# A change to a kernel

A Trainium2 kernel in raw Bass. Each change is traced through the code before it is run; then its result is given, and at the end why.

## The inputs

From the reference program:

~~~python
kernel_name = 'mk_perceiver_d1_seqx_r4_b5f116'
~~~

The reference program's inputs, by name, type and shape:

~~~text
x: float32 [2, 256, 256]
ctx_1024: float32 [2, 4096, 256]
mask_1x1xSxS2_bk0: bool [1, 1, 256, 4096]
L0_xattn_wq: float32 [256, 256]
L0_xattn_wk: float32 [256, 256]
L0_xattn_wv: float32 [256, 256]
L0_xattn_wo: float32 [256, 256]
L0_attn_Wq: float32 [256, 256]
L0_attn_bq: float32 [256]
L0_attn_Wk: float32 [256, 256]
L0_attn_bk: float32 [256]
L0_attn_Wv: float32 [256, 256]
L0_attn_bv: float32 [256]
L0_ffn_gate_w: float32 [256, 8]
L0_ffn_gate_up_w: float32 [8, 256, 1024]
L0_ffn_down_w: float32 [8, 512, 256]
~~~

## The kernel

This version passes the check below. Parts that the changes do not touch are left out, as marked.

~~~python
from contextlib import ExitStack
import concourse.bass as bass
from concourse import mybir
F32 = mybir.dt.float32
F32R = mybir.dt.float32r
BF16 = mybir.dt.bfloat16
I32 = mybir.dt.int32
U8 = mybir.dt.uint8
ALU = mybir.AluOpType
ACT = mybir.ActivationFunctionType
AX = mybir.AxisListType.X
P = 128
B, Q, E, S = 2, 256, 256, 4096
H, D = 16, 16
NH = B * H
T = B * Q // P
KIN = E // P
CK = 512
NC = S // CK
KT = S // P
UNITS = 8
UK = S // UNITS
UT = UK // P
PAIRS = NH // 2
PAIR_STEPS = 2 * UNITS
STEPS = PAIRS * PAIR_STEPS
GROUP = 16
NE, F = 8, 512
FT = F // P
PARTS = 2
MAX_ROW = 2 * D
ROWS = 3 * D + 2
GROUP_ROWS = 64
KEY_ROWS = ((0, 0), (D, 1), (MAX_ROW + 2, 0))
QUERY_ROWS = ((0, 0), (D, 0), (MAX_ROW + 2, 1))
LOADS = 2 * len(KEY_ROWS) * 16
LEAD_B = 5
LEAD_A = LEAD_B + PAIR_STEPS + 7
PE_UNITS = (1, 3, 5, 7)
POOL_UNITS = (0, 2, 4, 6)
PE_SLICE, POOL_SLICE = (len(units) * UT * Q // NC for units in (PE_UNITS, POOL_UNITS))
HALVES = 5
CHUNKS = B * NC
LAST_ODD = 11
BESIDE = {9: 1, 10: 3, 11: 3, 12: 3, 13: 4, 14: 4, 15: 4}
EARLY = sum(BESIDE.values())
HALF_STEPS = PAIR_STEPS // 2
HALF_KEYS = S // 2
QSLOTS = 4
PROBS = 7
RING = 3
BIG = 3.0e38
EPS = 1e-5
def k_buffer(c):
    return 1 if c % 2 and c <= LAST_ODD else 0
def k_uses(c):
    return sum(k_buffer(d) == k_buffer(c) for d in range(c))
def early_steps(c):
    first = sum(n for d, n in BESIDE.items() if d < c)
    return range(first, first + BESIDE.get(c, 0))
def unit_of(step):
    unit = step % PAIR_STEPS // 2
    return unit ^ (step % 2)
def head_of(step):
    return 2 * (step // PAIR_STEPS) + step % 2
def pool_units(step):
    return sum(unit_of(g) in POOL_UNITS for g in range(step + 1))
def rows_due(step):
    pair, last = divmod(step + LEAD_B + 1, PAIR_STEPS)
    return pair if last == 0 and 0 <= pair < PAIRS else None
def fold_due(step):
    pair = step // PAIR_STEPS - 1
    return pair if step % PAIR_STEPS == 1 and pair >= 0 else None
def ring_order():
    order = []
    for s in range(-LEAD_A, STEPS):
        if rows_due(s) is not None:
            order.append(("rows", rows_due(s), 0))
        if fold_due(s) is not None:
            order.append(("fold", fold_due(s), 0))
        if 0 <= s + LEAD_B < STEPS:
            order += [("scores", s + LEAD_B, 0), ("scores", s + LEAD_B, 1)]
    return order + [("fold", PAIRS - 1, 0)]
JOBS = ring_order()
TURN = {job: r for r, job in enumerate(JOBS)}
def perceiver_block(nc, x, ctx_in, mask_q, mask_k, wq, wk, wv, wo, sq, bq, sk, bk, sv, bv, gate_w, up_w, down_w, out):
    k_parts = nc.dram_tensor("k_parts", (PARTS, NH, D, S), F32, kind="Internal").ap()
    q_parts = nc.dram_tensor("q_parts", (PARTS, NH, D, Q), F32, kind="Internal").ap()
    with ExitStack() as ctx:
        def sb(name, shape, dt=F32):
            return ctx.enter_context(nc.sbuf_tensor(name, shape, dt))
        def sem(name):
            return ctx.enter_context(nc.semaphore(name))
        V = sb("V", [P, NH, KT, D + 1])
        qst = sb("qst", [P, QSLOTS, Q], F32R)
        xs = sb("xs", [P, T, E])
        xn = sb("xn", [P, T, E])
        xnT = sb("xnT", [P, KIN, B * Q])
        w_q = sb("w_q", [P, KIN, E])
        w_o = sb("w_o", [P, KIN, E])
        O = sb("O", [P, NH, Q // P, D + 1])
        norm = sb("norm", [P, NH, Q // P])
        any_kept = sb("any_kept", [P, NH, Q // P])
        neg_max = sb("neg_max", [P, NH, Q // P])
        neg_parts = sb("neg_parts", [P, 2, 2 * Q // P, 2])
        unit_max = sb("unit_max", [P, 2, 2 * Q // P, UNITS // 2])
        ident = sb("ident", [P, P])
        ident_bf = sb("ident_bf", [P, P], BF16)
        fold = sb("fold", [P, 32])
        stats = sb("stats", [P, T, 6])
        mean_var = sb("mean_var", [P, T, 2])
        var_eps = sb("var_eps", [P, T])
        rstd = sb("rstd", [P, T])
        neg_half = sb("neg_half", [P, T])
        bias_qk = sb("bias_qk", [P, 2, KIN])
        bias_v = sb("bias_v", [1, E])
        ones_row = sb("ones_row", [1, P])
        group_bias = sb("group_bias", [P, P // GROUP, GROUP])
        w_g = sb("w_g", [P, KIN, NE])
        rank = sb("rank", [P, NE])
        lg = sb("lg", [P, 8, T, NE])
        tk = sb("tk", [P, 8, T])
        wgt = sb("wgt", [P, NE, T])
        with ExitStack() as phase:
            def of_phase(name, shape, dt=F32):
                return phase.enter_context(nc.sbuf_tensor(name, shape, dt))
# ... lines 127 to 135 left out
        with ExitStack() as phase:
            def of_phase(name, shape, dt=F32):
                return phase.enter_context(nc.sbuf_tensor(name, shape, dt))
# ... lines 139 to 144 left out
        def probs(g):
            slot = g % PROBS
            return probs_main[:, slot, :] if slot < PROBS - 1 else xn[:].rearrange("p t e -> p (t e)")
        def kst(half):
            slot = half % HALVES
            return kst_first[:, :] if slot == 0 else kst_late[:, slot - 1, :]
        with ExitStack() as phase:
            def of_phase(name, shape, dt=F32):
                return phase.enter_context(nc.sbuf_tensor(name, shape, dt))
# ... lines 154 to 168 left out
        oT = w_q[:].rearrange("p a n -> p (a n)")
        unused = xnT[:].bitcast(BF16).rearrange("p a t -> p (a t)")
        up_sb = V_flat[:, 0:2 * KIN * 2 * F].rearrange("p (s a n) -> p s a n", s=2, a=KIN)
        down_sb = V_flat[:, 4096:4096 + 2 * FT * E].rearrange("p (s a n) -> p s a n", s=2, a=FT)
        self_w = V_flat[:, 6144:6144 + 3 * KIN * E].rearrange("p (w a n) -> p w a n", w=3, a=KIN)
        at = half
# ... lines 175 to 184 left out
        ps_a = ctx.enter_context(nc.psum_tensor("ps_a", [P, 2, 1024], F32))
        ring = ctx.enter_context(nc.psum_tensor("ring", [P, RING, 512], F32))
        ps_v = ctx.enter_context(nc.psum_tensor("ps_v", [P, 512], F32))
        BANK = [ps_a[:, 0, 0:512], ps_a[:, 0, 512:1024], ps_a[:, 1, 0:512], ps_a[:, 1, 512:1024],
# ... lines 189 to 199 left out
        pool_consts, v_ones, consts = (sem(n) for n in ("pool_consts", "v_ones", "consts"))
# ... lines 201 to 203 left out
        xnT_ps, xnT_ready = (sem(n) for n in ("xnT_ps", "xnT_ready"))
# ... lines 205 to 211 left out
        a_ps, a_max, max_ready, neg_high, neg_ready = (sem(n) for n in (
            "a_ps", "a_max", "max_ready", "neg_high", "neg_ready"))
# ... lines 214 to 226 left out
        K_BANK, V_BANK = (ring[:, 0, :], ring[:, 1, :]), (ring[:, 2, :], ps_v[:, :])
        def projected(t):
            return BANK[t][:, E:2 * E] if t < T // 2 else BANK[4 + t][:, 0:E]
        @block.sync
        def _(sp):
# ... lines 232 to 244 left out
            def serve_chunk(c):
                b, j = c // NC, k_buffer(c)
                if c < CHUNKS - 2:
                    sp.wait_ge(ctx_split, c + 1)
                    sp.dma_start(ctx_raw[:, c % 2], ctx_in[c + 2]).then_inc(ctx_in_s[c % 2], 16)
                for e in range(2):
                    sp.wait_ge(kl_ready[e], c + 1)
                    rows = k_parts[:, b * H + e * 8:b * H + e * 8 + 8].rearrange("a h d k -> (h d) a k")
                    keys = slice(c % NC * CK, (c % NC + 1) * CK)
                    sp.dma_start(rows[:, :, keys], kp[j][:, e].bitcast(F32)).then_inc(k_out[j][e], 16)
            def load_keys(half):
                pair, at = half // 2, half % 2 * HALF_KEYS
                for side in range(2):
                    n, base = 2 * pair + side, GROUP_ROWS * side
                    keys = slice(at, at + HALF_KEYS)
                    for row, part in KEY_ROWS:
                        sp.dma_start(kst(half)[base + row:base + row + D, :].bitcast(F32),
                                     k_parts[part, n, :, keys]).then_inc(stack_in[half % HALVES], 16)
            def load_queries(pair):
                slot = pair % QSLOTS
                for side in range(2):
                    n, base = 2 * pair + side, GROUP_ROWS * side
                    for row, part in QUERY_ROWS:
                        sp.dma_start(qst[base + row:base + row + D, slot, :].bitcast(F32),
                                     q_parts[part, n]).then_inc(q_in[slot], 16)
            def serve_q():
                for e in range(KIN):
                    sp.wait_ge(q_split, e + 1)
                    for a in range(PARTS):
                        to = q_parts[a].rearrange("(b h) d q -> (h d) b q", b=B)[e * P:(e + 1) * P]
                        sp.dma_start(to, qp[:, a, e, :].bitcast(F32).rearrange("p (b q) -> p b q", b=B)).then_inc(q_out, 16)
            def batch_stored():
                for j in range(2):
                    for e in range(2):
                        sp.wait_ge(k_out[j][e], 16 * NC // 2)
# ... lines 280 to 302 left out
            def load_up(e, s):
                sp.dma_start(up_sb[:, s], up_w[e]).then_inc(up_in[s], 16)
            def load_down(e, s):
                sp.dma_start(down_sb[:, s], down_w[e].rearrange("(a p) n -> p a n", p=P)).then_inc(down_in[s], 16)
            for half in range(HALVES, 2 * PAIRS):
                last = HALF_STEPS * (half - HALVES + 1) - 1
                sp.wait_ge(ring_full, TURN["scores", last, 1] + 1)
                load_keys(half)
                if half % 2 == 0 and half // 2 >= QSLOTS:
                    load_queries(half // 2)
                late = (last + 1 - STEPS // 2) // HALF_STEPS - 2
# ... lines 314 to 321 left out
                        sp.dma_start(self_w[:, m], w).then_inc(self_in, 16)
            with sp.Fori(0, NE // 2 - 1) as i:
                for s in range(2):
                    e = sp.snap(i * 2 + (s + 2))
                    sp.wait_ge(up_split, i * 2 + (s + 1))
                    load_up(e, s)
                    sp.wait_ge(down_split, i * 2 + (s + 1))
                    load_down(e, s)
            sp.wait_ge(summed, NE * T + 1)
            sp.dma_start(out.rearrange("(t p) e -> p t e", p=P), xs[:]).then_inc(out_done, 16)
            sp.wait_ge(out_done, 16)
        @block.gpsimd
        def _(pool):
            pool.memset(neg_half[:], -0.5).then_inc(pool_consts, 1)
            pool.memset(ident[:], 0.0).then_inc(pool_consts, 1)
            pool.memset(fold[:], 0.0).then_inc(pool_consts, 1)
            pool.memset(group_bias[:], 0.0).then_inc(pool_consts, 1)
            pool.wait_ge(pool_consts, 4)
            pool.affine_select(out=ident[:], in_=ident[:], compare_op=ALU.not_equal, fill=1.0, base=0,
                               pattern=[[-1, P]], channel_multiplier=1).then_inc(consts, 1)
            def rstds(n):
                pool.wait_ge(var_ready, n + 1)
                pool.tensor_tensor(rstd[:], var_eps[:], neg_half[:], ALU.pow).then_inc(rstd_ready, 1)
            pool.wait_ge(consts, 1)
            for side in range(2):
                rows = slice(GROUP_ROWS * side + MAX_ROW, GROUP_ROWS * side + MAX_ROW + 2)
                pool.memset(kst_first[rows, :].bitcast(F32), 1.0).then_inc(ones_set, 1)
                pool.memset(qst[rows, :, :].bitcast(F32), 0.0).then_inc(pool_consts, 1)
            pool.wait_ge(pool_consts, 6)
            pool.sem_inc(max_rows_clear, 1)
            pool.memset(V[:, 0:H, :, D:D + 1], 1.0).then_inc(v_ones, 1)
            rstds(0)
            def low_chunk(c):
                pool.wait_ge(ctx_high_ready, c + 1)
                pool.tensor_tensor(ctx_low[:, c % 2], ctx_raw[:, c % 2], ctx_high[:, c % 2].bitcast(F32),
                                   ALU.subtract).then_inc(ctx_split, 1)
            pool.wait_ge(ctx_split, 2)
            for c in range(2, 6):
                low_chunk(c)
            for g in range(4):
                pool.affine_select(out=fold[:], in_=fold[:], compare_op=ALU.not_equal, fill=1.0, base=-32 * g,
                                   pattern=[[-1, 32]], channel_multiplier=1).then_inc(pool_consts, 1)
                pool.wait_ge(pool_consts, 7 + g)
            pool.affine_select(out=group_bias[:], in_=group_bias[:], compare_op=ALU.is_ge, fill=-BIG, base=0,
                               pattern=[[-GROUP, P // GROUP], [0, GROUP]], channel_multiplier=1).then_inc(pool_consts, 1)
            pool.wait_ge(pool_consts, 11)
            pool.affine_select(out=group_bias[:], in_=group_bias[:], compare_op=ALU.is_ge, fill=-BIG, base=GROUP - 1,
                               pattern=[[GROUP, P // GROUP], [0, GROUP]], channel_multiplier=-1).then_inc(consts, 1)
            pool.wait_ge(consts, 3)
            def set_ones(slot):
                for side in range(2):
                    rows = slice(GROUP_ROWS * side + MAX_ROW, GROUP_ROWS * side + MAX_ROW + 2)
                    pool.memset(kst(slot)[rows, :].bitcast(F32), 1.0).then_inc(ones_set, 1)
                pool.wait_ge(ones_set, 2 * (slot + 1))
            for c in range(6, 9):
                low_chunk(c)
            pool.wait_ge(ctx_split, 9)
            pool.wait_ge(q_out, 16 * PARTS * KIN)
            set_ones(1)
            for c in range(9, 11):
                low_chunk(c)
# ... lines 383 to 390 left out
            for e in range(2):
                pool.wait_ge(k_out[1][e], 16 * k_uses(LAST_ODD) + 16)
            set_ones(2)
            for c in range(14, CHUNKS):
                low_chunk(c)
            pool.wait_ge(v_ps, 2 * CHUNKS)
            for slot in range(3, HALVES):
                set_ones(slot)
            def mask_unit(g):
                pool.wait_ge(ring_done, TURN["scores", g, 1] + 1)
                tile = probs(g)
                keep = mask_int[:, POOL_UNITS.index(unit_of(g))].rearrange("p k q -> p (k q)")
                pool.tensor_tensor(tile.bitcast(I32), tile.bitcast(I32), keep, ALU.mult).then_inc(pool_masked, 1)
            def split_max(pair):
                pool.wait_ge(max_ready, pair + 1)
                heads = neg_max[:, 2 * pair:2 * pair + 2, :].rearrange("p n t -> p (n t)")
                high, low = neg_parts[:, pair % 2, :, 0], neg_parts[:, pair % 2, :, 1]
                pool.tensor_copy(high.bitcast(F32R), heads).then_inc(neg_high, 1)
                pool.wait_ge(neg_high, pair + 1)
                pool.tensor_tensor(low.bitcast(F32R), heads, high, ALU.subtract).then_inc(neg_ready, 1)
            def clear_max_rows(pair):
                pool.wait_ge(ring_full, TURN["scores", PAIR_STEPS * (pair + 1) - 1, 1] + 1)
                pool.wait_ge(pool_masked, pool_units(PAIR_STEPS * (pair + 1) + 1))
                for side in range(2):
                    rows = slice(GROUP_ROWS * side + MAX_ROW, GROUP_ROWS * side + MAX_ROW + 2)
                    pool.memset(qst[rows, pair % QSLOTS, :].bitcast(F32), 0.0).then_inc(max_rows_clear, 1)
                pool.wait_ge(max_rows_clear, 2 * pair + 3)
            split_max(0)
            for g in range(STEPS):
                pair, i = divmod(g, PAIR_STEPS)
                if unit_of(g) in POOL_UNITS:
                    mask_unit(g)
                if i == 1 and 1 <= pair <= PAIRS - QSLOTS:
                    clear_max_rows(pair - 1)
                if i == 9 and pair + 1 < PAIRS:
                    split_max(pair + 1)
            rstds(1)
            def low_weights(base, e):
                s = e % 2
                pool.wait_ge(up_high_ready, base + (e + 1))
                pool.tensor_tensor(up_low[:, s], up_sb[:, s], up_high[:, s].bitcast(F32),
                                   ALU.subtract).then_inc(up_split, 1)
                pool.wait_ge(down_high_ready, base + (e + 1))
                pool.tensor_tensor(down_low[:, s], down_sb[:, s], down_high[:, s].bitcast(F32),
                                   ALU.subtract).then_inc(down_split, 1)
            pool.wait_ge(xn_ready, 2 * T)
            low_weights(0, 0)
            rstds(2)
            pool.wait_ge(xnT_split, T)
            low_weights(0, 1)
            with pool.Fori(0, NE // 2 - 1) as i:
                for j in range(2):
                    low_weights(i * 2, j + 2)
        @block.scalar
        def _(act):
            act.wait_ge(consts, 1)
            act.activation(ident_bf[:], ident[:], ACT.Copy).then_inc(consts, 1)
            def high_chunk(c):
                j = c % 2
                act.wait_ge(ctx_in_s[j], 16 * (c // 2 + 1))
                if c >= 2:
                    act.wait_ge(v_ps, 2 * (c - 1))
                act.activation(ctx_high[:, j], ctx_raw[:, j], ACT.Copy).then_inc(ctx_high_ready, 1)
            def store_kv(c):
                b, j = c // NC, k_buffer(c)
                for e in range(2):
                    if k_uses(c):
                        act.wait_ge(k_out[j][e], 16 * k_uses(c))
                    act.wait_ge(k_ps, 2 * c + e + 1)
                    act.activation(kp[j][:, e, 0, :], K_BANK[e], ACT.Copy).then_inc(kh_ready, 1)
                if b == 0:
                    act.wait_ge(mask_k_in, 16)
                    part = slice(c * POOL_SLICE, (c + 1) * POOL_SLICE)
                    raw = slice(part.start + len(PE_UNITS) * UT * Q, part.stop + len(PE_UNITS) * UT * Q)
                    act.activation(mask_int_flat[:, part], raw_k_flat[:, raw], ACT.Copy).then_inc(masks_ready, 1)
                if c == NC:
                    act.wait_ge(masks_ready, 3 * NC)
                for v in range(2):
                    act.wait_ge(v_ps, 2 * c + v + 1)
                    tiles = c % NC * (CK // P) + 2 * v
                    act.activation(V[:, b * H:(b + 1) * H, tiles:tiles + 2, 0:D],
                                   V_BANK[v].rearrange("p (k h d) -> p h k d", k=2, h=H),
                                   ACT.Copy).then_inc(v_stored[v], 1)
                if c < CHUNKS - 2:
                    high_chunk(c + 2)
            for w, arrived in enumerate((wk_in, wv_in)):
                act.wait_ge(arrived, 16)
                act.activation(w_high[:, w], w_raw[:, w], ACT.Copy).then_inc(w_high_ready, 1)
                high_chunk(w)
            def turn_x():
                for k in range(T // 2):
                    act.wait_ge(xnT_ps, 2 * (k + 1))
                    act.activation(xnT[:, :, k * 2 * P:(k + 1) * 2 * P].rearrange("p a (t q) -> p t a q", t=2),
                                   BANK[k].rearrange("p (t a q) -> p t a q", t=2, a=KIN), ACT.Copy).then_inc(xnT_ready, 2)
            def high_q():
                for e in range(KIN):
                    act.wait_ge(q_ps, e + 1)
                    act.activation(qp[:, 0, e, :], BANK[2 + e], ACT.Copy, scale=float(D) ** -0.5).then_inc(q_high, 1)
            for c in range(CHUNKS):
                store_kv(c)
# ... lines 491 to 494 left out
            def copy_xnT(n):
                for t in range(T):
                    act.wait_ge(xnT_ps, T * n + t + 1)
                    act.activation(xnT[:, :, t * P:(t + 1) * P],
                                   BANK[t][:, 0:E].rearrange("p (a q) -> p a q", a=KIN), ACT.Copy).then_inc(xnT_ready, 1)
            def copy_aT(first, last):
                for t in range(first, last):
                    act.wait_ge(aT_ps, t + 1)
                    act.activation(aT[:, t, :], BANK[t][:, 0:E], ACT.Copy).then_inc(aT_ready, 1)
            def exp_half(g, c):
                act.wait_ge(ring_full, TURN["scores", g, c] + 1)
                if c == 0 and g >= PROBS:
                    act.wait_ge(pv_done, g - PROBS + 1)
                act.activation(probs(g)[:, c * 512:(c + 1) * 512], ring[:, TURN["scores", g, c] % RING, :],
                               ACT.Exp).then_inc(ring_done, 1)
            def copy_rows(pair):
                turn = TURN["rows", pair, 0]
                act.wait_ge(ring_full, turn + 1)
                for side in range(2):
                    rows = slice(GROUP_ROWS * side + MAX_ROW, GROUP_ROWS * side + MAX_ROW + 2)
                    ins = act.activation(qst[rows, pair % QSLOTS, :], ring[rows, turn % RING, 0:Q], ACT.Copy)
                ins.then_inc(ring_done, 1)
            def copy_oT(pair):
                act.wait_ge(pv_done, PAIR_STEPS * (pair + 1))
                act.activation(oT[:], ps_v[:, :], ACT.Copy).then_inc(oT_ready, 1)
            def store_o(pair):
                turn = TURN["fold", pair, 0]
                act.wait_ge(ring_full, turn + 1)
                act.activation(O[:, 2 * pair:2 * pair + 2, :, :].rearrange("p n t d -> p (n t d)"),
                               ring[:, turn % RING, 0:4 * (D + 1)], ACT.Copy).then_inc(ring_done, 1)
            for e in range(2):
                act.wait_ge(k_out[0][e], 16 * k_uses(CHUNKS - 1) + 16)
            for kind, n, c in JOBS[:-1]:
# ... lines 528 to 531 left out
                else:
                    exp_half(n, c)
                    done = n - LEAD_B + 1
                    if c == 0 and done > 0 and done % PAIR_STEPS == 0:
                        copy_oT(done // PAIR_STEPS - 1)
            copy_oT(PAIRS - 1)
            store_o(PAIRS - 1)
            def high_up(base, e):
                s = e % 2
                act.wait_ge(up_in[s], base * 8 + 16 * (e // 2 + 1))
                if e >= 2:
                    act.wait_ge(up_ps, base * FT + FT * (e - 1))
                act.activation(up_high[:, s], up_sb[:, s], ACT.Copy).then_inc(up_high_ready, 1)
            def high_down(base, e):
                s = e % 2
                act.wait_ge(down_in[s], base * 8 + 16 * (e // 2 + 1))
                if e >= 2:
                    act.wait_ge(down_ps, base * T + T * (e - 1))
                act.activation(down_high[:, s], down_sb[:, s], ACT.Copy).then_inc(down_high_ready, 1)
            copy_aT(0, T // 2)
            copy_aT(T // 2, T)
# ... lines 553 to 556 left out
            for m, to in enumerate((q2T, k2T)):
                for e in range(KIN):
                    act.wait_ge(qk2_ps, 2 * m + e + 1)
                    act.activation(to[:, e, :], BANK[4 + 2 * m + e], ACT.Identity,
                                   bias=bias_qk[:, m, e:e + 1]).then_inc(qk2_ready, 1)
            for t in range(T):
                act.wait_ge(s2_ready, t + 1)
                act.activation(p2[:, t, :], s2[:, t, :], ACT.Exp, bias=tk[:, 1, t:t + 1],
                               accum_out=tk[:, 2, t:t + 1]).then_inc(p2_ready, 1)
            for t in range(T):
                act.wait_ge(p2T_ps, t + 1)
                act.activation(p2T[:, t, :], BANK[t][:, 256:384], ACT.Copy).then_inc(p2T_ready, 1)
            high_up(0, 1)
            high_down(0, 1)
            for t in range(T):
                act.wait_ge(xnT_ps, 2 * T + t + 1)
                at = slice(t * P, (t + 1) * P)
                act.activation(xnT[:, :, at], BANK[4 + t][:, 0:E].rearrange("p (a q) -> p a q", a=KIN),
                               ACT.Copy).then_inc(xnT_ready, 1)
                act.wait_ge(xnT_ready, 2 * T + t + 1)
                act.activation(xnT_high[:, :, at], xnT[:, :, at], ACT.Copy).then_inc(xnT_high_ready, 1)
            act.wait_ge(gate_sub, 1)
            act.activation(lg[:, 1], lg[:, 0], ACT.Exp).then_inc(gate_exp, 1)
            def gates(base, e):
                for f in range(FT):
                    act.wait_ge(up_ps, base * FT + (FT * e + f + 1))
                    act.activation(silu[:, f % 2, :], BANK[2 * (f % 2)], ACT.Silu).then_inc(silu_ready, 1)
                    act.wait_ge(hid_ready, base * FT + (FT * e + f + 1))
                    act.activation(hid_high[:, e % 2, f, :], hid[:, f % 2, :], ACT.Copy).then_inc(hid_high_ready, 1)
            gates(0, 0)
            with act.Fori(0, NE // 2 - 1) as i:
                for j in range(2):
                    high_up(i * 2, j + 2)
# ... lines 590 to 593 left out
        def _(dve):
            count = [0]
            def link(ins):
                count[0] += 1
                ins.then_inc(dve_own, 1)
                dve.wait_ge(dve_own, count[0])
            def mark(ins):
                count[0] += 1
                ins.then_inc(dve_own, 1)
            def tile_stats(first, last, update=None):
                done = {}
                for t in range(first, last + 2):
                    if t < last and update:
                        mark(update(t))
                        done["xs", t] = count[0]
# ... lines 609 to 616 left out
            def layer_norm(n):
                dve.wait_ge(dve_own, count[0])
                dve.tensor_scalar(var_eps[:], mean_var[:, :, 1], EPS, None, ALU.add).then_inc(var_ready, 1)
                dve.wait_ge(rstd_ready, n + 1)
                for t in range(T):
                    dve.tensor_scalar(xn[:, t, :], xs[:, t, :], mean_var[:, t, 0:1], rstd[:, t:t + 1],
                                      ALU.subtract, ALU.mult).then_inc(xn_ready, 1)
            dve.sem_inc(summed, 1)
            def low_chunk(c):
                dve.wait_ge(ctx_high_ready, c + 1)
                dve.tensor_tensor(ctx_low[:, c % 2], ctx_raw[:, c % 2], ctx_high[:, c % 2].bitcast(F32),
                                  ALU.subtract).then_inc(ctx_split, 1)
            def low_k(c, e):
                part = kp[k_buffer(c)][:, e]
                dve.wait_ge(kh_ready, 2 * c + e + 1)
                dve.tensor_tensor(part[:, 1, :], K_BANK[e], part[:, 0, :].bitcast(F32),
                                  ALU.subtract).then_inc(kl_ready[e], 1)
            def read_masks(c):
                dve.wait_ge(mask_k_in, 16)
                part = slice(c * PE_SLICE, (c + 1) * PE_SLICE)
                dve.tensor_scalar(mask_turned_flat[:, part], raw_k_flat[:, part], BIG, -BIG, ALU.mult,
                                  ALU.add).then_inc(masks_ready, 1)
                dve.wait_ge(mask_q_in, 16)
                keys = slice(c * CK, (c + 1) * CK)
                dve.tensor_scalar(mask_bias[:, :, keys], raw_q[:, :, keys], BIG, -BIG, ALU.mult,
                                  ALU.add).then_inc(masks_ready, 1)
            for w in range(2):
                dve.wait_ge(w_high_ready, w + 1)
                dve.tensor_tensor(w_low[:, w], w_raw[:, w], w_high[:, w].bitcast(F32),
                                  ALU.subtract).then_inc(w_split, 1)
                low_chunk(w)
            dve.wait_ge(x_in, 16)
            tile_stats(0, T)
            layer_norm(0)
            def split_q():
                for e in range(KIN):
                    dve.wait_ge(q_high, e + 1)
                    dve.scalar_tensor_tensor(qp[:, 1, e, :], BANK[2 + e], float(D) ** -0.5,
                                             qp[:, 0, e, :].bitcast(F32), ALU.mult, ALU.subtract).then_inc(q_split, 1)
            def maxima(a):
                t, keys = a % PAIR_STEPS // 2 % 2, a % PAIR_STEPS // 4
                pair, side = a // PAIR_STEPS, a % 2
                dve.wait_ge(a_ps, a + 1)
                dve.tensor_tensor_reduce(unused[:, a % 2 * 1024:(a % 2 + 1) * 1024], ps_a[:, a % 2, :],
                                         mask_bias[:, t, keys * 1024:(keys + 1) * 1024],
                                         1.0, -BIG, ALU.add, ALU.max,
                                         unit_max[:, pair % 2, 2 * side + t, keys:keys + 1]).then_inc(a_max, 1)
            def negate_max(pair):
                dve.wait_ge(a_max, PAIR_STEPS * (pair + 1))
                dve.tensor_reduce(neg_max[:, 2 * pair:2 * pair + 2, :].rearrange("p n t -> p (n t)"),
                                  unit_max[:, pair % 2], AX, ALU.max, negate=True).then_inc(max_ready, 1)
            def maximum(a):
                maxima(a)
                if a % PAIR_STEPS == PAIR_STEPS - 1:
                    negate_max(a // PAIR_STEPS)
# ... lines 672 to 693 left out
            def normalise(b):
                heads = slice(b * H, (b + 1) * H)
                kept = any_kept[:, heads, :]
                link(dve.tensor_scalar(kept, neg_max[:, heads, :], 1e38, None, ALU.is_lt))
                dve.wait_ge(ring_done, TURN["fold", (b + 1) * H // 2 - 1, 0] + 1)
                link(dve.tensor_tensor(norm[:, heads, :], O[:, heads, :, D], kept, ALU.mult))
                link(dve.reciprocal(norm[:, heads, :], norm[:, heads, :]))
                link(dve.tensor_tensor(norm[:, heads, :], norm[:, heads, :], kept, ALU.mult))
                for t in range(2):
                    dve.tensor_tensor(attn[:, 2 * b + t, :].rearrange("p (h d) -> p h d", h=H),
                                      O[:, heads, t, 0:D], norm[:, heads, t:t + 1].broadcast_to([P, H, D]),
                                      ALU.mult).then_inc(attn_ready, 1)
            def add_attention(t):
                dve.wait_ge(wo_ps, t + 1)
                return dve.tensor_tensor(xs[:, t, :], xs[:, t, :], projected(t), ALU.add)
# ... lines 709 to 715 left out
            def copy_values(tiles):
                for t in tiles:
                    dve.wait_ge(v2_ps, t + 1)
                    dve.tensor_copy(v2[:, t, :], BANK[t][:, 0:E]).then_inc(v2_ready, 1)
            copy_values(range(T // 2))
            group_b = group_bias[:].rearrange("p a b -> p (a b)")
# ... lines 722 to 730 left out
            def add_self_attention(t):
                dve.wait_ge(o2_ps, t + 1)
                return dve.scalar_tensor_tensor(xs[:, t, :], BANK[4 + t][:, 256:512], tk[:, 3, t:t + 1], xs[:, t, :],
                                                ALU.mult, ALU.add)
            tile_stats(0, T, add_self_attention)
            layer_norm(2)
            for t in range(T):
                dve.wait_ge(xnT_high_ready, t + 1)
                at = slice(t * P, (t + 1) * P)
                dve.tensor_tensor(xnT_low[:, :, at], xnT[:, :, at], xnT_high[:, :, at].bitcast(F32),
                                  ALU.subtract).then_inc(xnT_split, 1)
            def wide(col):
                return col.rearrange("p (t o) -> p t o", o=1).broadcast_to([P, T, NE])
# ... lines 744 to 746 left out
            link(dve.tensor_reduce(tk[:, 4, :], logits, AX, ALU.max))
            dve.tensor_tensor(lg[:, 0], logits, wide(tk[:, 4, :]), ALU.subtract).then_inc(gate_sub, 1)
            def softmax():
                dve.wait_ge(gate_exp, 1)
                link(dve.tensor_reduce(tk[:, 5, :], lg[:, 1], AX, ALU.add))
                link(dve.reciprocal(tk[:, 5, :], tk[:, 5, :]))
                link(dve.tensor_tensor(lg[:, 2], lg[:, 1], wide(tk[:, 5, :]), ALU.mult))
            def pick(values, best, chosen):
                link(dve.tensor_reduce(tk[:, best, :], values, AX, ALU.max))
                link(dve.tensor_tensor(lg[:, 3], values, wide(tk[:, best, :]), ALU.is_equal))
                link(dve.tensor_tensor(lg[:, 3], lg[:, 3], ranks, ALU.mult))
                link(dve.tensor_reduce(tk[:, 4, :], lg[:, 3], AX, ALU.max))
                link(dve.tensor_tensor(chosen, lg[:, 3], wide(tk[:, 4, :]), ALU.is_equal))
            def pick_first():
                pick(lg[:, 2], 6, lg[:, 4])
                link(dve.scalar_tensor_tensor(lg[:, 5], lg[:, 4], -2.0, lg[:, 2], ALU.mult, ALU.add))
            def expert_weights():
                link(dve.tensor_tensor(tk[:, 5, :], tk[:, 6, :], tk[:, 7, :], ALU.add))
                link(dve.reciprocal(tk[:, 5, :], tk[:, 5, :]))
                link(dve.tensor_tensor(lg[:, 4], lg[:, 4], lg[:, 6], ALU.add))
                link(dve.tensor_tensor(lg[:, 4], lg[:, 4], lg[:, 2], ALU.mult))
                link(dve.tensor_tensor(wgt[:].rearrange("p n t -> p t n"), lg[:, 4], wide(tk[:, 5, :]), ALU.mult))
            def hidden(base, e, beside=()):
                for f in range(FT):
                    dve.wait_ge(silu_ready, base * FT + (FT * e + f + 1))
                    dve.tensor_tensor(hid[:, f % 2, :], silu[:, f % 2, :], BANK[2 * (f % 2) + 1],
                                      ALU.mult).then_inc(hid_ready, 1)
                    dve.wait_ge(hid_high_ready, base * FT + (FT * e + f + 1))
                    dve.tensor_tensor(hid_low[:, e % 2, f, :], hid[:, f % 2, :], hid_high[:, e % 2, f, :].bitcast(F32),
                                      ALU.subtract).then_inc(hid_split, 1)
                    if beside:
                        beside[f]()
            def add_expert(base, e):
                for t in range(T):
                    dve.wait_ge(down_ps, base * T + (T * e + t + 1))
                    dve.scalar_tensor_tensor(xs[:, t, :], BANK[4 + t][:, 0:E], wgt[:, base + e, t:t + 1],
                                             xs[:, t, :], ALU.mult, ALU.add).then_inc(summed, 1)
# ... lines 784 to 792 left out
        def _(pe):
            def transpose_xn(n, first_bank):
                for t in range(T):
                    pe.wait_ge(xn_ready, T * n + t + 1)
                    for a in range(KIN):
                        ins = pe.transpose(BANK[first_bank + t][:, a * P:(a + 1) * P], xn[:, t, a * P:(a + 1) * P],
                                           ident[:])
                    ins.then_inc(xnT_ps, 1)
            def product(out, high, low, to_high, to_low, start, stop):
                pe.matmul(out, high, to_high, start=start, stop=False)
                pe.matmul(out, high, to_low, start=False, stop=False)
                return pe.matmul(out, low, to_high, start=False, stop=stop)
            def project_k(c, e):
                if c:
                    pe.wait_ge(kl_ready[e], c)
                for a in range(KIN):
                    cols = slice(e * P, (e + 1) * P)
                    ins = product(K_BANK[e], w_high[:, 0, a, cols], w_low[:, 0, a, cols],
                                  ctx_high[:, c % 2, a, :], ctx_low[:, c % 2, a, :], a == 0, a == KIN - 1)
                ins.then_inc(k_ps, 1)
# ... lines 813 to 824 left out
            def turn_x():
                for t in range(T):
                    pe.wait_ge(xn_ready, t + 1)
                    for a in range(KIN):
                        at = ((t % 2) * KIN + a) * P
                        ins = pe.transpose(BANK[t // 2][:, at:at + P], xn[:, t, a * P:(a + 1) * P], ident[:])
                    ins.then_inc(xnT_ps, 1)
            def project_q():
                pe.wait_ge(wq_in, 16)
                pe.wait_ge(xnT_ready, T)
                for e in range(KIN):
                    for a in range(KIN):
                        ins = pe.matmul(BANK[2 + e], w_q[:, a, e * P:(e + 1) * P], xnT[:, a, :],
                                        start=(a == 0), stop=(a == KIN - 1))
                    ins.then_inc(q_ps, 1)
            def scores_for_max(a, c):
                pair, side = a // PAIR_STEPS, a % 2
                half, base, slot = a // HALF_STEPS, GROUP_ROWS * side, pair % QSLOTS
                t, keys = a % PAIR_STEPS // 2 % 2, a % HALF_STEPS // 4
                if c == 0:
                    if a % HALF_STEPS == 0:
                        pe.wait_ge(ones_set, 2 * min(half + 1, HALVES))
                        pe.wait_ge(stack_in[half % HALVES], LOADS * (half // HALVES + 1))
                    if a % PAIR_STEPS == 0:
                        pe.wait_ge(q_in[slot], LOADS * (pair // QSLOTS + 1))
                        pe.wait_ge(max_rows_clear, 2 * max(pair - QSLOTS + 1, 0) + 1)
                    if a >= 2:
                        pe.wait_ge(a_max, a - 1)
                at = keys * 1024 + c * 512
                ins = pe.matmul(ps_a[:, a % 2, c * 512:(c + 1) * 512], qst[base:base + ROWS, slot, t * P:(t + 1) * P],
                                kst(half)[base:base + ROWS, at:at + 512], start=True, stop=True)
                if c == 1:
                    ins.then_inc(a_ps, 1)
            def take_turn(job):
                if TURN[job] >= RING:
                    pe.wait_ge(ring_done, TURN[job] - RING + 1)
                return ring[:, TURN[job] % RING, :]
            def turn_max(pair):
                pe.wait_ge(neg_ready, pair + 1)
                bank = take_turn(("rows", pair, 0))
                for t in range(2):
                    for side in range(2):
                        at = GROUP_ROWS * side + MAX_ROW
                        ins = pe.matmul(bank[at:at + 2, t * P:(t + 1) * P],
                                        neg_parts[:, pair % 2, 2 * side + t, :],
                                        ident[:], start=True, stop=True)
                ins.then_inc(ring_full, 1)
            def add_mask(g, c):
                bias = mask_turned[:, PE_UNITS.index(unit_of(g))].rearrange("p k q -> p (k q)")
                rows = slice(GROUP_ROWS * c, GROUP_ROWS * (c + 1))
                bank = take_turn(("scores", g, c))
                for h in range(2):
                    pe.matmul(bank[GROUP_ROWS * h:GROUP_ROWS * (h + 1), :], ident_bf[rows, rows],
                              bias[rows, h * 512:(h + 1) * 512], start=True, stop=False, skip_group_check=True)
            def scores(g, c, k):
                masked = unit_of(g) in PE_UNITS
                half, base, slot = g // HALF_STEPS, GROUP_ROWS * (g % 2), g // PAIR_STEPS % QSLOTS
                if g % PAIR_STEPS == 0 and c == 0 and k == 0:
                    pe.wait_ge(ring_done, TURN["rows", g // PAIR_STEPS, 0] + 1)
                if k == 0:
                    take_turn(("scores", g, c))
                bank = ring[:, TURN["scores", g, c] % RING, :]
                key = unit_of(g) % (UNITS // 2) * UK + (2 * c + k) * P
                ins = pe.matmul(bank[:, k * Q:(k + 1) * Q], kst(half)[base:base + ROWS, key:key + P],
                                qst[base:base + ROWS, slot, :], start=not masked, stop=True, skip_group_check=masked)
                if k == 1:
                    ins.then_inc(ring_full, 1)
            def values(g):
                n, u, side = head_of(g), unit_of(g), g % 2
                if u in POOL_UNITS:
                    pe.wait_ge(pool_masked, pool_units(g))
                else:
                    pe.wait_ge(ring_done, TURN["scores", g, 1] + 1)
                if g % PAIR_STEPS == 0 and g > 0:
                    pe.wait_ge(oT_ready, g // PAIR_STEPS)
                for k in range(UT):
                    ins = pe.matmul(ps_v[32 * k:32 * k + D + 1, side * Q:(side + 1) * Q], V[:, n, u * UT + k, :],
                                    probs(g)[:, k * Q:(k + 1) * Q], start=(u == 0 and side == 0),
                                    stop=(g % PAIR_STEPS >= PAIR_STEPS - 2), skip_group_check=True)
                ins.then_inc(pv_done, 1)
            def fold_o(pair):
                pe.wait_ge(oT_ready, pair + 1)
                bank = take_turn(("fold", pair, 0))
                for k in range(4):
                    ins = pe.matmul(bank[:, k * (D + 1):(k + 1) * (D + 1)], oT[:, k * P:(k + 1) * P], fold[:, 0:D + 1],
                                    start=True, stop=True)
                ins.then_inc(ring_full, 1)
            def early_max(a):
                for c in range(2):
                    scores_for_max(a, c)
# ... lines 915 to 943 left out
            def turn_attn(first, last):
                for t in range(first, last):
                    pe.wait_ge(attn_ready, t + 1)
                    for a in range(KIN):
                        ins = pe.transpose(BANK[t][:, a * P:(a + 1) * P], attn[:, t, a * P:(a + 1) * P], ident[:])
                    ins.then_inc(aT_ps, 1)
            def project_attn(first, last):
                pe.wait_ge(wo_in, 16)
                for t in range(first, last):
                    pe.wait_ge(aT_ready, t + 1)
                    for a in range(KIN):
                        ins = pe.matmul(projected(t), aT[:, t, a * P:(a + 1) * P], w_o[:, a, :],
                                        start=(a == 0), stop=(a == KIN - 1))
                    ins.then_inc(wo_ps, 1)
            def step(s):
                a, g = s + LEAD_A, s + LEAD_B
                if rows_due(s) is not None:
                    turn_max(rows_due(s))
                if fold_due(s) is not None:
                    fold_o(fold_due(s))
                if 0 <= g < STEPS and unit_of(g) in PE_UNITS:
                    for c in range(2):
                        add_mask(g, c)
                for c in range(2):
                    if 0 <= g < STEPS:
                        scores(g, c, 0)
                    if a < STEPS:
                        scores_for_max(a, c)
                    if 0 <= g < STEPS:
                        scores(g, c, 1)
                if s > 0 and s % 2:
                    values(s - 1)
                    values(s)
            for s in range(EARLY - LEAD_A, STEPS):
                step(s)
            pe.wait_ge(a_max, STEPS)
            turn_attn(0, T // 2)
            fold_o(PAIRS - 1)
            project_attn(0, T // 2)
            turn_attn(T // 2, T)
            project_attn(T // 2, T)
            transpose_xn(1, 0)
            pe.wait_ge(self_in, 48)
            pe.wait_ge(xnT_ready, 2 * T)
            for m, w in enumerate((self_w[:, 0], self_w[:, 1])):
                for e in range(KIN):
                    for a in range(KIN):
                        ins = pe.matmul(BANK[4 + 2 * m + e], w[:, a, e * P:(e + 1) * P], xnT[:, a, :],
                                        start=(a == 0), stop=(a == KIN - 1))
                    ins.then_inc(qk2_ps, 1)
            pe.wait_ge(small_in, 64)
            def self_values(tiles):
                for t in tiles:
                    for a in range(KIN):
                        pe.matmul(BANK[t][:, 0:E], xnT[:, a, t * P:(t + 1) * P], self_w[:, 2, a, :],
                                  start=(a == 0), stop=False)
                    pe.matmul(BANK[t][:, 0:E], ones_row[:], bias_v[:], start=False, stop=True).then_inc(v2_ps, 1)
            self_values(range(T // 2))
            pe.wait_ge(qk2_ready, 2 * KIN)
            for t in range(T):
                for e in range(KIN):
                    ins = pe.matmul(BANK[4 + t][:, 0:P], q2T[:, e, t * P:(t + 1) * P], k2T[:, e, t * P:(t + 1) * P],
                                    start=(e == 0), stop=(e == KIN - 1))
                ins.then_inc(s2_ps, 1)
            self_values(range(T // 2, T))
            for t in range(T):
                pe.wait_ge(p2_ready, t + 1)
                pe.wait_ge(v2_ready, t + 1)
                pe.transpose(BANK[t][:, 256:384], p2[:, t, :], ident[:]).then_inc(p2T_ps, 1)
            for t in range(T):
                pe.wait_ge(p2T_ready, t + 1)
                pe.matmul(BANK[4 + t][:, 256:512], p2T[:, t, :], v2[:, t, :], start=True, stop=True).then_inc(o2_ps, 1)
            transpose_xn(2, 4)
            pe.wait_ge(xnT_ready, 3 * T)
            for t in range(T):
                for a in range(KIN):
                    ins = pe.matmul(BANK[7][:, t * NE:(t + 1) * NE], xnT[:, a, t * P:(t + 1) * P], w_g[:, a, :],
                                    start=(a == 0), stop=(a == KIN - 1))
            ins.then_inc(gate_ps, 1)
            def up(base, e):
                pe.wait_ge(up_split, base + (e + 1))
                for f in range(FT):
                    if e or f >= 2:
                        pe.wait_ge(hid_ready, base * FT + (FT * e + f - 1))
                    for m in range(2):
                        for a in range(KIN):
                            col = m * F + f * P
                            ins = product(BANK[2 * (f % 2) + m], up_high[:, e % 2, a, col:col + P],
                                          up_low[:, e % 2, a, col:col + P], xnT_high[:, a, :], xnT_low[:, a, :],
                                          a == 0, a == KIN - 1)
                    ins.then_inc(up_ps, 1)
            def down(base, e):
                pe.wait_ge(hid_split, base * FT + FT * (e + 1))
                pe.wait_ge(down_split, base + (e + 1))
                pe.wait_ge(summed, base * T + (T * e + 1))
                for t in range(T):
                    for f in range(FT):
                        cols = slice(t * P, (t + 1) * P)
                        ins = product(BANK[4 + t][:, 0:E], hid_high[:, e % 2, f, cols], hid_low[:, e % 2, f, cols],
                                      down_high[:, e % 2, f, :], down_low[:, e % 2, f, :], f == 0, f == FT - 1)
                    ins.then_inc(down_ps, 1)
# ... lines 1045 to 1054 left out
def kernel(x, ctx_1024, mask_1x1xSxS2_bk0, L0_xattn_wq, L0_xattn_wk, L0_xattn_wv, L0_xattn_wo, L0_attn_Wq,
# ... lines 1056 to 1060 left out
    def turned(w):
        return np.asarray(w).T.reshape(KIN, P, E).transpose(1, 0, 2)
    mask = np.asarray(mask_1x1xSxS2_bk0).reshape(Q, S)
    units = mask.T.reshape(UNITS, UK, Q)
    folded = [units[u].reshape(2, 2, 2, GROUP_ROWS, Q).transpose(0, 3, 2, 1, 4).reshape(P, UT, Q) for u in PE_UNITS]
    plain = [units[u].reshape(UT, P, Q).transpose(1, 0, 2) for u in POOL_UNITS]
    turned_mask = np.concatenate(folded + plain, axis=1)
# ... lines 1068 to 1079 left out
    args = {name: nc.dram_tensor(name, a.shape, mybir.dt.from_np(a.dtype), kind="ExternalInput").ap()
            for name, a in arrays.items()}
    out = nc.dram_tensor("out", (B * Q, E), F32, kind="ExternalOutput").ap()
# ... lines 1083 to 1086 left out
~~~

## The check

Each version is built for the chip and then run in the instruction-level simulator with its race detector on. The run must end, and the outputs must be finite and agree with the reference within bounds. A version can fail by a data race, a semaphore race, a deadlock, NaN or inf, wrong values, a read of memory that it has not written, or a refusal by the build. The simulator fills memory that was never written with NaN and refuses most reads of bytes that still belong to an earlier tile.

## Change 1, to the kernel above

~~~diff
--- before.py
+++ after.py
@@ -102,10 +102,11 @@
         norm = sb("norm", [P, NH, Q // P])
         any_kept = sb("any_kept", [P, NH, Q // P])
         neg_max = sb("neg_max", [P, NH, Q // P])
-        neg_parts = sb("neg_parts", [P, 2, 2 * Q // P, 2])
+        neg_parts = sb("neg_parts", [P, 2, Q // P, 2, GROUP_ROWS], F32R)
         unit_max = sb("unit_max", [P, 2, 2 * Q // P, UNITS // 2])
         ident = sb("ident", [P, P])
         ident_bf = sb("ident_bf", [P, P], BF16)
+        ident_r = sb("ident_r", [P, P], F32R)
         fold = sb("fold", [P, 32])
         stats = sb("stats", [P, T, 6])
         mean_var = sb("mean_var", [P, T, 2])
@@ -334,9 +335,10 @@
         def _(pool):
             pool.memset(neg_half[:], -0.5).then_inc(pool_consts, 1)
             pool.memset(ident[:], 0.0).then_inc(pool_consts, 1)
+            pool.memset(neg_parts[:].bitcast(F32), 0.0).then_inc(pool_consts, 1)
             pool.memset(fold[:], 0.0).then_inc(pool_consts, 1)
             pool.memset(group_bias[:], 0.0).then_inc(pool_consts, 1)
-            pool.wait_ge(pool_consts, 4)
+            pool.wait_ge(pool_consts, 5)
             pool.affine_select(out=ident[:], in_=ident[:], compare_op=ALU.not_equal, fill=1.0, base=0,
                                pattern=[[-1, P]], channel_multiplier=1).then_inc(consts, 1)
             def rstds(n):
@@ -347,7 +349,7 @@
                 rows = slice(GROUP_ROWS * side + MAX_ROW, GROUP_ROWS * side + MAX_ROW + 2)
                 pool.memset(kst_first[rows, :].bitcast(F32), 1.0).then_inc(ones_set, 1)
                 pool.memset(qst[rows, :, :].bitcast(F32), 0.0).then_inc(pool_consts, 1)
-            pool.wait_ge(pool_consts, 6)
+            pool.wait_ge(pool_consts, 7)
             pool.sem_inc(max_rows_clear, 1)
             pool.memset(V[:, 0:H, :, D:D + 1], 1.0).then_inc(v_ones, 1)
             rstds(0)
@@ -361,10 +363,10 @@
             for g in range(4):
                 pool.affine_select(out=fold[:], in_=fold[:], compare_op=ALU.not_equal, fill=1.0, base=-32 * g,
                                    pattern=[[-1, 32]], channel_multiplier=1).then_inc(pool_consts, 1)
-                pool.wait_ge(pool_consts, 7 + g)
+                pool.wait_ge(pool_consts, 8 + g)
             pool.affine_select(out=group_bias[:], in_=group_bias[:], compare_op=ALU.is_ge, fill=-BIG, base=0,
                                pattern=[[-GROUP, P // GROUP], [0, GROUP]], channel_multiplier=1).then_inc(pool_consts, 1)
-            pool.wait_ge(pool_consts, 11)
+            pool.wait_ge(pool_consts, 12)
             pool.affine_select(out=group_bias[:], in_=group_bias[:], compare_op=ALU.is_ge, fill=-BIG, base=GROUP - 1,
                                pattern=[[GROUP, P // GROUP], [0, GROUP]], channel_multiplier=-1).then_inc(consts, 1)
             pool.wait_ge(consts, 3)
@@ -403,11 +405,12 @@
                 pool.tensor_tensor(tile.bitcast(I32), tile.bitcast(I32), keep, ALU.mult).then_inc(pool_masked, 1)
             def split_max(pair):
                 pool.wait_ge(max_ready, pair + 1)
-                heads = neg_max[:, 2 * pair:2 * pair + 2, :].rearrange("p n t -> p (n t)")
-                high, low = neg_parts[:, pair % 2, :, 0], neg_parts[:, pair % 2, :, 1]
-                pool.tensor_copy(high.bitcast(F32R), heads).then_inc(neg_high, 1)
+                heads = neg_max[:, 2 * pair:2 * pair + 2, :]
+                parts = neg_parts[:, pair % 2].rearrange("p t n c -> p n t c")
+                high, low = parts[:, :, :, MAX_ROW], parts[:, :, :, MAX_ROW + 1]
+                pool.tensor_copy(high, heads).then_inc(neg_high, 1)
                 pool.wait_ge(neg_high, pair + 1)
-                pool.tensor_tensor(low.bitcast(F32R), heads, high, ALU.subtract).then_inc(neg_ready, 1)
+                pool.tensor_tensor(low, heads, high.bitcast(F32), ALU.subtract).then_inc(neg_ready, 1)
             def clear_max_rows(pair):
                 pool.wait_ge(ring_full, TURN["scores", PAIR_STEPS * (pair + 1) - 1, 1] + 1)
                 pool.wait_ge(pool_masked, pool_units(PAIR_STEPS * (pair + 1) + 1))
@@ -444,6 +447,7 @@
         @block.scalar
         def _(act):
             act.wait_ge(consts, 1)
+            act.activation(ident_r[:], ident[:], ACT.Copy)
             act.activation(ident_bf[:], ident[:], ACT.Copy).then_inc(consts, 1)
             def high_chunk(c):
                 j = c % 2
@@ -863,11 +867,9 @@
                 pe.wait_ge(neg_ready, pair + 1)
                 bank = take_turn(("rows", pair, 0))
                 for t in range(2):
-                    for side in range(2):
-                        at = GROUP_ROWS * side + MAX_ROW
-                        ins = pe.matmul(bank[at:at + 2, t * P:(t + 1) * P],
-                                        neg_parts[:, pair % 2, 2 * side + t, :],
-                                        ident[:], start=True, stop=True)
+                    both = neg_parts[:, pair % 2, t].rearrange("p n c -> p (n c)")
+                    ins = pe.matmul(bank[:, t * P:(t + 1) * P], both, ident_r[:],
+                                    start=True, stop=True)
                 ins.then_inc(ring_full, 1)
             def add_mask(g, c):
                 bias = mask_turned[:, PE_UNITS.index(unit_of(g))].rearrange("p k q -> p (k q)")
@@ -971,8 +973,7 @@
                         scores_for_max(a, c)
                     if 0 <= g < STEPS:
                         scores(g, c, 1)
-                if s > 0 and s % 2:
-                    values(s - 1)
+                if s >= 0:
                     values(s)
             for s in range(EARLY - LEAD_A, STEPS):
                 step(s)
@@ -1014,8 +1015,8 @@
                 pe.wait_ge(p2T_ready, t + 1)
                 pe.matmul(BANK[4 + t][:, 256:512], p2T[:, t, :], v2[:, t, :], start=True, stop=True).then_inc(o2_ps, 1)
             transpose_xn(2, 4)
-            pe.wait_ge(xnT_ready, 3 * T)
             for t in range(T):
+                pe.wait_ge(xnT_ready, 2 * T + t + 1)
                 for a in range(KIN):
                     ins = pe.matmul(BANK[7][:, t * NE:(t + 1) * NE], xnT[:, a, t * P:(t + 1) * P], w_g[:, a, :],
                                     start=(a == 0), stop=(a == KIN - 1))
~~~

### Trace

1. The hunks, in order.
   - `neg_parts` becomes `[P, 2, 2, 2, 64]` F32R (64 to 2048 bytes per partition). `ident_r` is new, `[P, P]` F32R, 512 bytes.
   - Pool: a memset of `neg_parts` incrementing `pool_consts`; the threshold goes 4 to 5.
   - Pool: thresholds 6 to 7, `7 + g` to `8 + g`, 11 to 12.
   - `split_max`: high and low go to columns 32 and 33 of each 64-column block.
   - ACT: a copy of `ident` into `ident_r` with no increment.
   - `turn_max`: two 128-row F32R matmuls into a ring bank replace four 2-row ones.
   - `step`: `values(s)` runs at every s >= 0, not in pairs on odd s.
   - Gate matmuls: one `xnT_ready` wait of `3 * T` becomes a per-t wait of `2 * T + t + 1`; PSUM `BANK[7]`.

2. Space. Growth is 1984 + 512 = 2496 bytes per partition. Many allocations are left out, so the total cannot be formed. Nothing printed shows an overflow.

3. Do the `pool_consts` counts still match? Five memsets (neg_half, ident, neg_parts, fold, group_bias) give 5. The two `qst` memsets give 7. Fold selects for g = 0..3 give 8, 9, 10, 11, matching `8 + g`. The first group_bias select gives 12. Every printed wait on this semaphore is Pool's own, so the numbering holds.

4. `split_max` addressing. `neg_max[:, 2*pair:2*pair+2, :]` is (n, t) = (2, 2). `parts` is a permutation to (n, t, c), so high is (2, 2) at c = 32 and low the same at c = 33. In `turn_max`, `both` for a fixed t is (n c) = 128 columns, so head n lands at output rows 64n + 32 and 64n + 33. `copy_rows` reads rows `64*side + 32` onward, 2 of them. The layouts agree. The other 62 columns per block are zero from the memset, which precedes through `wait_ge(pool_consts, 5)`.

5. Types. High is rounded to F32R on output and read back with `high.bitcast(F32)` for the subtraction; low is written F32R. Both matmul operands are then F32R. `qst` already takes an F32-viewed memset before serving as an F32R operand. Identity entries are 0 and 1, so the transposed high and low keep their values.

6. Is `ident_r` visible to PE without its own increment? The next ACT instruction writes `ident_bf` and increments `consts`. The Trainium skill's TensorE page gives ScalarE a strict FIFO queue, but FIFO issue alone need not order completion. The chain is `consts` reaching 3, Pool's `wait_ge(consts, 3)`, `split_max`, `neg_ready`, then PE. The only link resting on ACT order is the first activation completing before the second signals. `copy_rows` has that same form: two activations, only the last incrementing. Between the `ident_r` copy and the first `turn_max`, ACT also runs sixteen chunks. Small residual doubt, no visible fault.

7. The wider write in `turn_max`. It covers rows 0..127, columns 0..255 of the bank from `take_turn`, which waits `ring_done >= TURN - RING + 1`, so the previous occupant has been read. The second `start=True` clears bits, not data, and t = 1 uses other columns. The next occupant starts afresh: unmasked scores with start, masked ones through `add_mask` over both 64-row halves, fold with start. Clean.

8. Reuse of `neg_parts[:, pair % 2]`. `split_max(p+1)` waits `max_ready >= p+2`, which needs `a_max` up to 16(p+2), whose last PE scores issue at s = 16p + 3. `turn_max(p-1)` was issued at s = 16p - 22, earlier in PE's program order, and matmuls complete in program order. Ordered.

9. Can earlier `values` deadlock? At s = 0, `values(0)` (unit 0, Pool) needs `pool_masked >= 1`, hence exp of g = 0, whose scores issued at s = -5. At s = 16, `values(16)` needs `oT_ready >= 1`. ACT runs `copy_oT(0)` after `exp_half(20, 0)`; scores(20) issued at s = 15, and `pv_done = 16` comes from `values(15)`, also s = 15. At s = 16 the ring slot for ("scores", 21, 1) needs the exp of ("scores", 20, 0), which precedes that copy. The last trip, s = 255, still issues `values(255)`. No cycle.

10. Accumulation in `ps_v`. `start` needs u == 0 and side 0, true only at g % 16 == 0. Order of g stays 0, 1, 2, ..., so the first `values` of each pair still clears the bits. Each `values(g)` has its own mask or exp wait. `exp_half(g, 0)` waits `pv_done >= g - 6`, now met sooner. This reordering is sound.

11. The gate hunk. T = 4. `transpose_xn(2, 4)` writes `BANK[first_bank + t][:, a * P:(a + 1) * P]`: t = 0 in BANK[4], up to t = 3 in BANK[7], columns 0..255. ACT evacuates with `xnT[:, :, at], BANK[4 + t][:, 0:E]` and increments `xnT_ready`: 9 after BANK[4], 10, 11, and 12 only after BANK[7] has been read. The gate matmuls write `BANK[7][:, t * NE:(t + 1) * NE]`.

12. Is the BANK[7] write at t = 0 still held behind ACT's read? The removed wait was `xnT_ready >= 12`. Now t = 0 waits for 9, which says only that BANK[4] was copied. PE then writes BANK[7] columns 0..7 with start, while ACT still owes the `xnT_high` copy for t = 0 and two operations each for t = 1 and t = 2 before its read of BANK[7]. At t = 1 and t = 2 the thresholds 10 and 11 likewise leave that read open, and columns 8..23 are written. Only t = 3 waits for 12.

13. Does another wait close it? After `transpose_xn(2, 4)` no other PE wait is printed before the gate matmuls. ACT's `wait_ge(xnT_ps, 2 * T + t + 1)` orders its read after the transpose, not against the later matmul. PE order protects the transpose write only. Nothing orders ACT's read of BANK[7] with PE's gate writes. They share bytes, bank and quadrants, and the skill's PSUM page says such pairs on one bank and quadrant may collide. If the matmul lands first, logits replace transposed activations in `xnT` for tile 3: wrong values as a consequence of the race.

14. Weighing. The attention edits close in counts, layout and order; the remaining doubts are the unseen space total and `ident_r`. The gate wait leaves an unordered write/read on BANK[7] on every schedule, so the race detector is expected to report it before any output comparison. The forecast is a data race on PSUM.

Verdict before the run: it fails with a data race (chance of passing: 4 in 100).

### Result

The version failed with a data race.

~~~text
PsumBankConflict: PSUM bank conflict (core 0): Activation READ(ps_v) and the earlier PE WRITE(ps_v) both use PSUM bank 7, partitions 0-31, and nothing orders them: the earlier instruction is PE instruction #3828 and engine Activation is only synchronized with PE instructions through #3824.
Prior Instruction I-9330 :  PE Matmult out=[dt.float32@ps_v_set+8:[[512, 128], [1, 8]]] in=[dt.float32@w_g_set+8:[[16, 128], [1, 8]], dt.float32@xnT_set+640:[[1024, 128], [1, 128]]] start_tensor_calc=False stop_tensor_calc=True tile_size=(128, 128) tile_position=(0, 0) 
Current Instruction I-2736 : ACT Activation wait:S[xnT_ps]>=12 out=[dt.float32@xnT_set+384:[[1024, 128], [512, 2], [1, 128]]] in=[dt.float32@ps_v_set:[[512, 128], [1, 256]], 0, 1, 0] func=ActivationFunctionType.Copy  update:S[xnT_ready]++1
~~~

## Trying a fix

Step 12 found this fault. The PE write at `ps_v_set+8`, instruction #3828, is the gate matmul for t = 1, a = 1; the Activation read is the tile 3 copy to `xnT_set+384`. Its `xnT_ps>=12` reaches only #3824, the last transpose. The first gate matmul must wait for `xnT_ready` 12.

~~~diff
--- before.py
+++ after.py
@@ -1016,6 +1016,6 @@
                 pe.matmul(BANK[4 + t][:, 256:512], p2T[:, t, :], v2[:, t, :], start=True, stop=True).then_inc(o2_ps, 1)
             transpose_xn(2, 4)
+            pe.wait_ge(xnT_ready, 3 * T)
             for t in range(T):
-                pe.wait_ge(xnT_ready, 2 * T + t + 1)
                 for a in range(KIN):
                     ins = pe.matmul(BANK[7][:, t * NE:(t + 1) * NE], xnT[:, a, t * P:(t + 1) * P], w_g[:, a, :],
~~~

`xnT_ready` reaches 12 only after ACT has read `BANK[7]` for tile 3, so every gate matmul now follows that read. ACT's copies need only `xnT_ps`, already issued, so the wait closes no cycle. No count or space changes, and the attention edits stay. The run got past `turn_max` and `values` to report this conflict, which eases the doubt over `ident_r`; wrong values, compared only at the end, remain a small risk. Chance of passing: 95 in 100.

The patched version passed the check.

The pass confirms that the restored wait for 12 closes the `BANK[7]` conflict; the patched version was not run on a chip. It cures the fault and gives up the overlap of gate matmuls for t = 0 to 2 with later ACT copies. "must wait" holds only while gate outputs use `BANK[7]` and that bank still holds a transpose awaiting ACT's read; another bank for the gate outputs would need left-out readers changed. "need only `xnT_ps`" is false: ACT's `xnT_high` copies wait on `xnT_ready`, which ACT itself increments.

## Why change 1 failed

Two engines on one PSUM bank and quadrant need an order between them, as the Trainium skill's PSUM page states. Before the change, PE's single wait for `3 * T` placed all gate matmuls after ACT's last read of the transposes.

A chip can be harmed (not run): overlap raises a collision error with wrong data, and a matmul that lands first overwrites columns that ACT has yet to copy into `xnT`.

The trace in hindsight. The forecast of the trace was right, and steps 11 to 13 decided it. Step 13 also named the right reason why ACT's `xnT_ps` wait does not help. Step 2 could not form the space total, which rested on left-out allocations; the patched version keeps both new sizes and was built. It also keeps the `ident_r` copy about which step 6 had a doubt, so the check accepts it; that settles nothing about the chip for `ident_r`. Step 7 is false for pair 0: its rows job has turn 0, below `RING`, so `take_turn` does not wait there, and the order of that wider write after the reads of `K_BANK[0]`, the same bank, rests on other waits, which the step did not name; the patched version keeps this write and passed.

To carry over. When one wait for a whole set of evacuations is split into a wait per tile, check the output bank of the consumer as well as its inputs: if that bank still holds a later tile awaiting another engine's read, the early thresholds do not cover it.
